# Random-feature mixing and int8 gated feed-forward, each with residual layer norm

A Trainium2 kernel in raw Bass for eight cores, and a series of changes to it. Each change is traced through the code, then its result is given.

Each of eight cores takes 2048 tokens. Matmul units form random features of the tokens and of the input weights in PSUM banks, the vector and scalar engines turn them into exponentials, and a second set of matmuls, a residual add and a layer norm give `x1k`, which is transposed into `x1t`. The gated feed-forward then does each two-by-two block product with seven block matmuls instead of eight, using block sums made on gpsimd and vector, and a final layer norm writes the output. SBUF buffers sit at fixed offsets and many share the same bytes at different times. `Prog` keeps one queue per engine; `mark` increments a semaphore and returns a token, `wait` turns tokens into semaphore waits, and the `freed` entries hand PSUM banks from their reader to the next matmul.

## The reference

~~~python
import numpy as np
import jax
import jax.numpy as jnp
def _softmax(x, axis=-1):
    return jax.nn.softmax(x, axis=axis)
def _gelu(x):
    return jax.nn.gelu(x, approximate=True)
def _silu(x):
    return jax.nn.silu(x)
def _sigmoid(x):
    return jax.nn.sigmoid(x)
def _layernorm(x, axis=-1, eps=1e-5):
    m = jnp.mean(x, axis=axis, keepdims=True)
    v = jnp.var(x, axis=axis, keepdims=True)
    return (x - m) / jnp.sqrt(v + eps)
def _scatter_add(tgt, idx, src, axis=0):
    return tgt.at[idx].add(src)
def _segment_sum(src, seg, n):
    return jax.ops.segment_sum(src, seg, n)
kernel_name = 'mk_seq_postln_d1_jaxref_1024_9d717e'
def setup_inputs(seed: int = 0):
    np.random.seed(seed)
    _w = jnp.asarray
    def _L0_attn_setup():
        import jax, jax.numpy as jnp
        import numpy as np
        import math
        NUM_RFS = 1024
        DIM = 1024
        OUT_DIM = 1024
        B, S = (4, 2048)
        def _rfs(xw, ab, AB, gs):
            dot_products = jnp.einsum('...d,rd->...r', xw, ab[:, None] * gs)
            correction = (0.5 * jnp.sum(xw * xw, axis=-1))[..., None] * (ab * ab)
            return 1.0 / math.sqrt(NUM_RFS) * AB * jnp.exp(dot_products - correction)
        key = jax.random.key(seed)
        k1, k2, k3, k4 = jax.random.split(key, 4)
        x = jax.random.normal(k1, (B, S, DIM), dtype=jnp.float32) * 0.03
        input_weights = jax.random.normal(k2, (OUT_DIM, DIM), dtype=jnp.float32) * 0.03
        xis = jax.random.uniform(k3, (NUM_RFS,), dtype=jnp.float32) * 0.5
        proj_matrix = jax.random.normal(k4, (NUM_RFS, DIM), dtype=jnp.float32)
        return {'x': x, 'input_weights': input_weights, 'xis': xis, 'proj_matrix': proj_matrix}
    _L0_attn_in = _L0_attn_setup()
    def _L0_ffn_setup():
        import jax, jax.numpy as jnp
        import numpy as np
        DIM = 1024
        HIDDEN = 3072
        SCALE = 1.0 / 127.0
        def _dequant(w_int, dtype):
            return w_int.astype(dtype) * jnp.asarray(SCALE, dtype)
        key = jax.random.key(seed)
        k_x, k_g, k_u, k_d = jax.random.split(key, 4)
        x = jax.random.normal(k_x, (4, 2048, DIM), dtype=jnp.float32)
        w_gate = jax.random.randint(k_g, (HIDDEN, DIM), -127, 128, dtype=jnp.int32)
        w_up = jax.random.randint(k_u, (HIDDEN, DIM), -127, 128, dtype=jnp.int32)
        w_down = jax.random.randint(k_d, (DIM, HIDDEN), -127, 128, dtype=jnp.int32)
        return {'x': x, 'w_gate': w_gate, 'w_up': w_up, 'w_down': w_down}
    _L0_ffn_in = _L0_ffn_setup()
    _d = {
        "L0_attn_x": _L0_attn_in["x"],
        "L0_attn_input_weights": _L0_attn_in["input_weights"],
        "L0_attn_xis": _L0_attn_in["xis"],
        "L0_attn_proj_matrix": _L0_attn_in["proj_matrix"],
        "L0_ffn_w_gate": _L0_ffn_in["w_gate"],
        "L0_ffn_w_up": _L0_ffn_in["w_up"],
        "L0_ffn_w_down": _L0_ffn_in["w_down"],
    }
    _x0 = _d["L0_attn_x"]
    _d["L0_attn_x"] = jax.random.normal(jax.random.fold_in(jax.random.key(seed), 1), (2, 8192, 1024), dtype=_x0.dtype)
    del _x0
    return _d
def reference(L0_attn_x, L0_attn_input_weights, L0_attn_xis, L0_attn_proj_matrix, L0_ffn_w_gate, L0_ffn_w_up, L0_ffn_w_down):
    def _L0_attn_ref(x, input_weights, xis, proj_matrix):
        import jax, jax.numpy as jnp
        import numpy as np
        import math
        NUM_RFS = 1024
        DIM = 1024
        OUT_DIM = 1024
        B, S = (4, 2048)
        def _rfs(xw, ab, AB, gs):
            dot_products = jnp.einsum('...d,rd->...r', xw, ab[:, None] * gs)
            correction = (0.5 * jnp.sum(xw * xw, axis=-1))[..., None] * (ab * ab)
            return 1.0 / math.sqrt(NUM_RFS) * AB * jnp.exp(dot_products - correction)
        ab = xis
        AB = jnp.exp(xis)
        weights = _rfs(input_weights, ab, AB, proj_matrix)
        feats = _rfs(x, ab, AB, proj_matrix)
        return jnp.einsum('bsr,or->bso', feats, weights)
    def _L0_ffn_ref(x, w_gate, w_up, w_down):
        import jax, jax.numpy as jnp
        import numpy as np
        DIM = 1024
        HIDDEN = 3072
        SCALE = 1.0 / 127.0
        def _dequant(w_int, dtype):
            return w_int.astype(dtype) * jnp.asarray(SCALE, dtype)
        wg = _dequant(w_gate, x.dtype)
        wu = _dequant(w_up, x.dtype)
        wd = _dequant(w_down, x.dtype)
        gate = jnp.einsum('bsd,hd->bsh', x, wg)
        up = jnp.einsum('bsd,hd->bsh', x, wu)
        h = jax.nn.silu(gate) * up
        return jnp.einsum('bsh,dh->bsd', h, wd)
    x = L0_attn_x
    x = _layernorm(x + _L0_attn_ref(x, L0_attn_input_weights, L0_attn_xis, L0_attn_proj_matrix), axis=-1)
    x = _layernorm(x + _L0_ffn_ref(x, L0_ffn_w_gate, L0_ffn_w_up, L0_ffn_w_down), axis=-1)
    return x
~~~

## The kernel

This version passes the check below.

~~~python
import math
import numpy as np
import ml_dtypes
import concourse.bass as bass
import concourse.mybir as mybir
from concourse.bass_utils import run_bass_kernel_spmd
F32 = mybir.dt.float32
BF16 = mybir.dt.bfloat16
I8 = mybir.dt.int8
AF = mybir.ActivationFunctionType
OP = mybir.AluOpType
NCORES = 8
D = 1024
H = 3072
T = 2048
TILE = 512
NT = T // TILE
NM = T // 128
DK = D // 128
RC = D // 128
HC = H // 128
HP = HC // 2
LN32 = math.log(32.0)
KB = 1024
SLOT = 7 * 1024
A_BLOCK = {1: 4, 2: 5, 3: 0, 4: 1, 5: 6, 6: 3, 7: 2}
B_BLOCK = {1: 4, 2: 0, 3: 2, 4: 3, 5: 1, 6: 6, 7: 5}
SBUF0 = 16512
ENGINES = ("sync", "gpsimd", "vector", "scalar", "tensor")
class Prog:
    def __init__(self, nc):
        self.nc = nc
        self.q = {e: [] for e in ENGINES}
        self.sem = {}
        self.count = {}
        self.waited = {}
    def counter(self, name):
        if name not in self.sem:
            self.sem[name] = self.nc.alloc_semaphore(name)
            self.count[name] = 0
        return self.sem[name]
    def wait(self, eng, *tokens):
        for tok in tokens:
            if tok is None:
                continue
            name, val = tok
            if self.waited.get((eng, name), 0) >= val:
                continue
            self.waited[eng, name] = val
            self.q[eng].append(lambda e, h=self.sem[name], v=val: e.wait_ge(h, v))
    def run(self, eng, fn, *tokens):
        self.wait(eng, *tokens)
        self.q[eng].append(fn)
    def mark(self, eng, fn, *tokens, by=1, name=None):
        self.wait(eng, *tokens)
        name = name or "s_" + eng
        h = self.counter(name)
        self.count[name] += by
        self.q[eng].append(lambda e: fn(e).then_inc(h, by))
        return name, self.count[name]
    def dma(self, eng, name, dst, src, *tokens):
        return self.mark(eng, lambda e: e.dma_start(dst, src), *tokens, by=16, name=name)
def build_nc():
    nc = bass.Bass("TRN2", target_bir_lowering=False)
    xfm_h = nc.dram_tensor("xfm", [128, NT * 4096], F32, kind="ExternalInput")
    xtok_h = nc.dram_tensor("xtok", [T, D], F32, kind="ExternalInput")
    projT_h = nc.dram_tensor("projT", [128, 8192], F32, kind="ExternalInput")
    iwT_h = nc.dram_tensor("iwT", [128, 8192], F32, kind="ExternalInput")
    wgu_h = nc.dram_tensor("wgu", [128, HC * 2048], I8, kind="ExternalInput")
    wd_h = nc.dram_tensor("wd", [128, HC * 1024], I8, kind="ExternalInput")
    t_hbm = nc.dram_tensor("t_hbm", [128, 7, 6144], BF16, kind="Internal")
    x1_hbm = nc.dram_tensor("x1_hbm", [T, D], BF16, kind="Internal")
    xisc_h = nc.dram_tensor("xisc", [128, DK], F32, kind="ExternalInput")
    out_h = nc.dram_tensor("out", [T, D], F32, kind="ExternalOutput")
    p = Prog(nc)
    def at(name, kb, cols, dt):
        return nc.alloc_sbuf_tensor_at(name, [128, cols], dt, offset=SBUF0 + int(kb * KB))
    ident = at("ident", 0, 128, BF16)
    identsrc = at("identsrc", 0.25, 128, BF16)
    mhalf = at("mhalf", 0.5, 128, BF16)
    xisc = at("xisc_sb", 1, DK, F32)
    biasx = at("biasx", 1.0625, DK, F32)
    lnst = at("lnst", 1.125, 8 * 8, F32)
    lnst2 = at("lnst2", 1.375, 8 * 16, F32)
    proj = at("proj", 2, 8192, BF16)
    iw = at("iw", 18, 8192, BF16)
    xf = at("xf", 34, NT * 4096, BF16)
    wt = at("wt", 66, 8192, BF16)
    fe = at("fe", 82, NT * 4096, BF16)
    xtok = at("xtok_sb", 114, 4 * 1024, F32)
    sqw = at("sqw", 114, 8192, BF16)
    z1 = at("z1", 130, 3 * 1024, F32)
    sqx = at("sqx", 130, 2 * 4096, BF16)
    swbc = at("swbc", 146, 1024, F32)
    sbc = at("sbc", 150, 2 * 512, F32)
    arg = at("arg", 182, 2 * 1024, F32)
    junk = at("junk", 205, 1024, BF16)
    x1k = at("x1k", 58, 4 * 1024, BF16)
    x1t = at("x1t", 2, NT * 4096, BF16)
    xsum = at("xsum", 34, 2 * 3 * 2048, BF16)
    hact = at("hact", 58, HC * 2048, BF16)
    zh = at("zh", 58, HC * 1024, F32)
    ring = at("ring", 154, 2 * SLOT, BF16)
    ebuf = at("ebuf", 182, 4 * 512, F32)
    wbuf = at("wbuf", 190, 4 * 512, F32)
    stage = [at(f"stage{i}", kb, 7 * 512, BF16) for i, kb in enumerate((198, 190))]
    zd = at("zd", 2, 8 * 1024, F32)
    tbuf = [at(f"tbuf{i}", kb, 6144, BF16) for i, kb in enumerate((154, 34, 178))]
    sbuf = [at(f"sbuf{i}", kb, 6144, BF16) for i, kb in enumerate((46, 166))]
    xres = at("xres", 190, 8 * 1024, BF16)
    junk2 = at("junk2", 206, 512, BF16)
    P = nc.alloc_psum_tensor("P", [128, 8 * 512], F32)
    def bank(b, n=1):
        return P[:, b * 512:(b + n) * 512]
    freed = {b: None for b in range(8)}
    t_xis = p.dma("sync", "ld_xis", xisc[:, :], xisc_h[:, :])
    t_src = p.mark("vector", lambda e: e.memset(identsrc[:, :], 1.0))
    t_half = p.mark("vector", lambda e: e.memset(mhalf[:, :], -0.5))
    t_bias = p.mark("vector", lambda e: e.tensor_scalar_add(biasx[:, :], xisc[:, :], -LN32), t_xis)
    def load(name, dst, src, *tokens):
        return p.dma("gpsimd", name, dst, src, *tokens)
    ld_x, ld_pj, ld_iw = {}, {}, {}
    def load_x(t, k):
        o = t * 4096 + k * 1024
        ld_x[t, k] = load(f"ld_x{t}{k}", xf[:, o:o + 1024], xfm_h[:, o:o + 1024])
    def load_pj(g, k):
        o = g * 4096 + k * 1024
        ld_pj[g, k] = load(f"ld_pj{g}{k}", proj[:, o:o + 1024], projT_h[:, o:o + 1024])
    for k in range(4):
        load_x(0, k)
        load_pj(0, k)
    t_ident = p.mark("gpsimd", lambda e: e.affine_select(
        ident[:, :], identsrc[:, :], [[-1, 128]], OP.is_equal, 0.0, base=0, channel_multiplier=1), t_src)
    for k in range(4):
        load_pj(1, k)
    def sums(view, toks, plan):
        out = {0: toks, 1: toks}
        for o, eng in zip((6, 4, 5, 3, 2), plan):
            one_sum(out, o, view, toks, eng)
        return out
    def one_sum(out, o, view, toks, eng):
        i, j, op = {6: (0, 2, OP.add), 4: (0, 1, OP.add), 5: (3, 1, OP.add),
                    3: (3, 0, OP.subtract), 2: (2, 1, OP.subtract)}[o]
        behind = {3: out.get(5), 2: out.get(6)}.get(o, ())
        d, a, b = view(o), view(i), view(j)
        n = a.shape[-1]
        step = 512 if eng == "gpsimd" else n
        for c in range(0, n, step):
            out[o] = (p.mark(eng, lambda e, c=c: e.tensor_tensor(
                d[:, c:c + step], a[:, c:c + step], b[:, c:c + step], op), *toks, *behind),)
    def slot_block(s, i, lo=0, hi=1024):
        return ring[:, s * SLOT + i * 1024 + lo:s * SLOT + i * 1024 + hi]
    ld_stage, st_stage, stage_done = {}, {}, {}
    def stage_buf(s):
        return s % 2 if s < 4 else 0
    def stage_load(s):
        b = stage_buf(s)
        free = st_stage.get(s - 2 if s < 5 else s - 1)
        ld_stage[s] = load(f"ld_stage{b}", stage[b][:, 0:2048], wd_h[:, s * 2048:(s + 1) * 2048], free)
    def stage_sums(s):
        b = stage[stage_buf(s)]
        done = sums(lambda i: b[:, i * 512:(i + 1) * 512], (ld_stage[s],), ["gpsimd"] * 5)
        stage_done[s] = [done[o][0] for o in (6, 4, 5, 3, 2)]
    def stage_store(s):
        b = stage_buf(s)
        st_stage[s] = p.dma("gpsimd" if s < 4 else "sync", f"st_stage{s if s < 4 else 4}", t_hbm[:, :, s * 512:(s + 1) * 512],
                            stage[b][:, :].rearrange("p (k n) -> p k n", k=7), *stage_done[s])
    for t in (1, 2, 3):
        for k in range(4):
            load_x(t, k)
    for k in range(4):
        ld_iw[k] = load(f"ld_iw{k}", iw[:, k * 2048:(k + 1) * 2048], iwT_h[:, k * 2048:(k + 1) * 2048])
    for s in range(2):
        stage_load(s)
    ORDER = list(range(1, HP)) + [0]
    ld_ring, w_sum = {}, {}
    def load_ring(n, *tokens):
        s = n % 2
        ld_ring[n] = load(f"ld_ring{s}", ring[:, s * SLOT:s * SLOT + 4096],
                          wgu_h[:, ORDER[n] * 4096:(ORDER[n] + 1) * 4096], *tokens)
    def ring_sums(n, w):
        w_sum[n, w] = sums(lambda i: slot_block(n % 2, i, w * 512, w * 512 + 512), (ld_ring[n],), ["gpsimd"] * 5)
    for n in range(2):
        load_ring(n)
    ld_xt = {}
    z1_read = {}
    def load_xt(i):
        s = i % 4
        first = (ld_iw[3], sw_mm[0]) if i < 4 else ()
        ld_xt[i] = p.dma("sync", f"ld_xt{s}", xtok[:, s * 1024:(s + 1) * 1024],
                         xtok_h[i * 128:(i + 1) * 128, :], *first, z1_read.get(i - 4))
    s_ready, sbc_used = {}, {}
    sq_read = {}
    t_sq = {}
    def norm_x(t):
        o = (t % 2) * 4096
        for k in range(2):
            a, b = k * 2048, (k + 1) * 2048
            t_sq[t, k] = p.mark("vector", lambda e, a=a, b=b: e.tensor_tensor(
                sqx[:, o + a:o + b], xf[:, t * 4096 + a:t * 4096 + b], xf[:, t * 4096 + a:t * 4096 + b], OP.mult),
                ld_x[t, 2 * k], ld_x[t, 2 * k + 1], sq_read.get(t - 2))
    def norm_x_mm(t, b):
        o = (t % 2) * 4096
        for dk in range(DK):
            fn = lambda e, dk=dk: e.matmul(
                bank(b), mhalf[:, :], sqx[:, o + dk * 512:o + (dk + 1) * 512], start=(dk == 0), stop=(dk == DK - 1))
            if dk < DK - 1:
                p.run("tensor", fn, t_sq[t, dk // 4], t_half, freed[b])
            else:
                sq_read[t] = p.mark("tensor", fn)
        c = (t % 2) * 512
        s_ready[t] = p.mark("scalar", lambda e: e.activation(
            sbc[:, c:c + 512], bank(b), AF.Copy), sq_read[t], sbc_used.get(t - 2))
        freed[b] = s_ready[t]
    def norm_w(k):
        a, b = k * 2048, (k + 1) * 2048
        t_sq["w", k] = p.mark("vector", lambda e: e.tensor_tensor(
            sqw[:, a:b], iw[:, a:b], iw[:, a:b], OP.mult), ld_iw[k])
    unit = [0]
    arg_used = {}
    arg_n = [0]
    t_exp = {}
    def evict_exp(ps, sb, t_s, rc, width, out, t_mm):
        s = arg_n[0] % 2
        arg_n[0] += 1
        a = arg[:, s * 1024:s * 1024 + width]
        t_arg = p.mark("vector", lambda e: e.scalar_tensor_tensor(
            a, sb, xisc[:, rc:rc + 1], ps, OP.mult, OP.add), t_mm, t_s, t_xis, arg_used.get(s))
        t_out = p.mark("scalar", lambda e: e.activation(
            out, a, AF.Exp, bias=biasx[:, rc:rc + 1], scale=xisc[:, rc:rc + 1]), t_arg, t_bias)
        arg_used[s] = t_out
        return t_arg, t_out
    def feat_mm(rc, dk, t, b, g):
        lhsT = proj[:, g * 4096 + dk * 512 + (rc % 4) * 128:g * 4096 + dk * 512 + (rc % 4) * 128 + 128]
        rhs = xf[:, t * 4096 + dk * 512:t * 4096 + (dk + 1) * 512]
        fn = lambda e: e.matmul(bank(b), lhsT, rhs, start=(dk == 0), stop=(dk == DK - 1))
        w = (ld_x[t, dk // 2], ld_pj[g, dk // 2], freed[b] if dk == 0 else None)
        if dk == DK - 1:
            return p.mark("tensor", fn, *w)
        p.run("tensor", fn, *w)
        return None
    def feat_unit(t, g, mid=None):
        b0 = 4 * (unit[0] % 2)
        unit[0] += 1
        toks = {}
        for dk in range(DK):
            if dk == 6 and mid is not None:
                mid((b0 + 7) % 8)
            for j in range(4):
                toks[j] = feat_mm(4 * g + j, dk, t, b0 + j, g)
        return b0, toks
    def feat_evict(t, g, b0, toks):
        for j in range(4):
            rc = 4 * g + j
            o = (t % 2) * 512
            freed[b0 + j], t_exp[t, rc] = evict_exp(
                bank(b0 + j), sbc[:, o:o + 512], s_ready[t], rc, 512,
                fe[:, t * 4096 + rc * 512:t * 4096 + (rc + 1) * 512], toks[j])
            sbc_used[t] = freed[b0 + j]
    t_wexp = {}
    def w_mm(rc, dk, oh, b):
        lhsT = proj[:, (rc // 4) * 4096 + dk * 512 + (rc % 4) * 128:(rc // 4) * 4096 + dk * 512 + (rc % 4) * 128 + 128]
        rhs = iw[:, dk * 1024 + oh * 512:dk * 1024 + (oh + 1) * 512]
        fn = lambda e: e.matmul(bank(b), lhsT, rhs, start=(dk == 0), stop=(dk == DK - 1))
        w = (ld_iw[dk // 2], freed[b] if dk == 0 else None)
        if dk == DK - 1:
            return p.mark("tensor", fn, *w)
        p.run("tensor", fn, *w)
        return None
    def w_unit(n, mid=None):
        b0 = 4 * (unit[0] % 2)
        unit[0] += 1
        toks = {}
        for dk in range(DK):
            for j in range(2):
                for oh in range(2):
                    toks[j] = w_mm(2 * n + j, dk, oh, b0 + 2 * j + oh)
        if mid is not None:
            mid((b0 + 4) % 8 + 2)
        return b0, toks
    sw_ready = [None]
    def w_evict(n, b0, toks):
        for j in range(2):
            rc = 2 * n + j
            t_arg, t_wexp[rc] = evict_exp(bank(b0 + 2 * j, 2), swbc[:, :], sw_ready[0], rc, 1024,
                                          wt[:, rc * 1024:(rc + 1) * 1024], toks[j])
            freed[b0 + 2 * j] = freed[b0 + 2 * j + 1] = t_arg
    sw_mm = [None]
    def norm_w_mm(b):
        for dk in range(DK):
            for h in range(2):
                fn = lambda e, dk=dk, h=h: e.matmul(
                    bank(b + h), mhalf[:, :], sqw[:, dk * 1024 + h * 512:dk * 1024 + (h + 1) * 512],
                    start=(dk == 0), stop=(dk == DK - 1))
                if dk < DK - 1 or h == 0:
                    p.run("tensor", fn, t_sq["w", dk // 2], freed[b + h])
                else:
                    sw_mm[0] = p.mark("tensor", fn)
        sw_ready[0] = p.mark("scalar", lambda e: e.activation(swbc[:, :], bank(b, 2), AF.Copy), sw_mm[0])
        freed[b] = freed[b + 1] = sw_ready[0]
    norm_x(0)
    u = feat_unit(0, 0)
    norm_x_mm(0, 7)
    feat_evict(0, 0, *u)
    norm_x(1)
    u = feat_unit(0, 1)
    feat_evict(0, 1, *u)
    u = feat_unit(1, 0, mid=lambda b: norm_x_mm(1, b))
    norm_x(2)
    feat_evict(1, 0, *u)
    u = feat_unit(1, 1)
    norm_x(3)
    feat_evict(1, 1, *u)
    u = feat_unit(2, 0, mid=lambda b: norm_x_mm(2, b))
    feat_evict(2, 0, *u)
    norm_w(0)
    norm_w(1)
    u = feat_unit(2, 1)
    feat_evict(2, 1, *u)
    norm_w(2)
    norm_w(3)
    u = feat_unit(3, 0, mid=lambda b: norm_x_mm(3, b))
    feat_evict(3, 0, *u)
    for n in range(4):
        u = w_unit(n, mid=norm_w_mm if n == 0 else None)
        if n == 0:
            for i in range(4):
                load_xt(i)
        w_evict(n, *u)
    for s in range(2):
        stage_sums(s)
        stage_store(s)
    for n in range(2):
        for w in range(2):
            ring_sums(n, w)
        stage_load(n + 2)
    for s in range(2, 4):
        stage_sums(s)
        stage_store(s)
    u = feat_unit(3, 1)
    feat_evict(3, 1, *u)
    t_mm1 = ("s_tensor", p.count["s_tensor"])
    ln_done = {}
    def ln_stats(n, z, t_z):
        c = 8 * (n % 8)
        col = lambda j: lnst[:, c + j:c + j + 1]
        t_m = p.mark("vector", lambda e: e.tensor_scalar_mul(col(1), col(0), -1.0 / D), t_z)
        t_m2 = p.mark("vector", lambda e: e.scalar_tensor_tensor(
            col(2), col(1), -1.0, col(1), OP.mult, OP.mult), t_m)
        t_v = p.mark("vector", lambda e: e.tensor_scalar_add(col(3), col(2), 1e-5), t_m2)
        def root():
            t_s = p.mark("scalar", lambda e: e.activation(junk[:, :], z, AF.Square, accum_out=col(4)), t_z)
            t_l = p.mark("scalar", lambda e: e.activation(
                col(5), col(4), AF.Ln, bias=col(3), scale=1.0 / D), t_v, t_s)
            return p.mark("scalar", lambda e: e.activation(col(6), col(5), AF.Exp, scale=-0.5), t_l)
        return col(1), col(6), root
    def attn_mm(i, oh, rc, b):
        t, m = divmod(i, 4)
        lhsT = fe[:, t * 4096 + rc * 512 + m * 128:t * 4096 + rc * 512 + (m + 1) * 128]
        rhs = wt[:, rc * 1024 + oh * 512:rc * 1024 + (oh + 1) * 512]
        fn = lambda e: e.matmul(bank(b), lhsT, rhs, start=(rc == 0), stop=(rc == RC - 1))
        w = (t_exp[t, rc], t_wexp[rc], freed[b] if rc == 0 else None)
        if rc == RC - 1 and oh == 1:
            return p.mark("tensor", fn, *w)
        p.run("tensor", fn, *w)
        return None
    ln1 = {}
    def attn(i, between=None, later=None):
        b0 = 2 * ((i + 2) % 3)
        for rc in range(RC):
            for oh in range(2):
                tok = attn_mm(i, oh, rc, b0 + oh)
        s = i % 3
        z = z1[:, s * 1024:(s + 1) * 1024]
        xt = xtok[:, (i % 4) * 1024:(i % 4 + 1) * 1024]
        c = 8 * (i % 8)
        t_z = p.mark("vector", lambda e: e.scalar_tensor_tensor(
            z, bank(b0, 2), 1.0, xt, OP.mult, OP.add, accum_out=lnst[:, c:c + 1]),
            tok, ld_xt[i], ln1.get(i - 3))
        freed[b0] = freed[b0 + 1] = t_z
        z1_read[i] = t_z
        if i + 4 < NM:
            load_xt(i + 4)
        negm, rstd, root = ln_stats(i, z, t_z)
        t_r = []
        def apply():
            o = (i % 4) * 1024
            ln1[i] = p.mark("vector", lambda e: e.tensor_scalar(
                x1k[:, o:o + 1024], z, negm, rstd, OP.add, OP.mult),
                t_r[0], t_mm1, turned.get(i - 4), st_x1.get(i - 4))
            st_x1[i] = p.dma("sync", f"st_x1{i % 4}", x1_hbm[i * 128:(i + 1) * 128, :], x1k[:, o:o + 1024], ln1[i])
        if later is not None:
            later.extend([lambda: t_r.append(root()), apply])
            return
        t_r.append(root())
        if between is not None:
            between()
        apply()
    t_x1t, turned, st_x1 = {}, {}, {}
    def turn(i, b):
        t, m = divmod(i, 4)
        pt = bank(b).bitcast(BF16)
        for dk in range(DK):
            fn = lambda e, dk=dk: e.transpose(
                pt[:, dk * 128:(dk + 1) * 128], x1k[:, (i % 4) * 1024 + dk * 128:(i % 4) * 1024 + (dk + 1) * 128], ident[:, :])
            if dk == DK - 1:
                tok = p.mark("tensor", fn)
            else:
                p.run("tensor", fn, ln1[i], t_ident, freed[b] if dk == 0 else None)
        turned[i] = tok
        dst = x1t[:, t * 4096:(t + 1) * 4096].rearrange("p (dk n) -> p dk n", dk=DK)[:, :, m * 128:(m + 1) * 128]
        src = pt.rearrange("p (dk n) -> p dk n", dk=DK)
        t_x1t[i] = freed[b] = p.mark("scalar", lambda e: e.activation(dst, src, AF.Copy), tok, t_mm1)
    x_op = {}
    def x_block(pr, i):
        if i < 4:
            row, col = ((0, 0), (1, 1), (0, 1), (1, 0))[i]
            o = (2 * pr + col) * 4096 + row * 2048
            return x1t[:, o:o + 2048]
        o = (pr * 3 + i - 4) * 2048
        return xsum[:, o:o + 2048]
    def x_sum(pr, o, eng="vector"):
        toks = tuple(t_x1t[i] for i in range(8 * pr, 8 * pr + 8)) + (t_mm1,)
        out = x_op.setdefault(pr, {0: toks, 1: toks})
        one_sum(out, o, lambda i: x_block(pr, i), toks, eng)
    last_norm = []
    x_todo = [5, 3, 4, 6, 2]
    def x_sum_next():
        x_sum(0, x_todo.pop(0))
    for i in range(NM):
        attn(i, x_sum_next if 10 <= i < 15 else None, last_norm if i == NM - 1 else None)
        if i >= 2:
            turn(i - 2, 6 + i % 2)
    t_h = {}
    eb_free, wb_free = {}, {}
    unit_pe = {}
    def hslot(s, half, tile):
        o = s * 4096 + half * 2048 + tile * 512
        return hact[:, o:o + 512]
    def product(k, n, pr, w, b, start, stop, *tokens):
        i, j = A_BLOCK[k], B_BLOCK[k]
        for dk in range(4):
            lhsT = slot_block(n % 2, i, w * 512 + dk * 128, w * 512 + (dk + 1) * 128)
            rhs = x_block(pr, j)[:, dk * 512:(dk + 1) * 512]
            fn = lambda e, dk=dk, lhsT=lhsT, rhs=rhs: e.matmul(
                bank(b), lhsT, rhs, start=(start and dk == 0), stop=(stop and dk == 3),
                skip_group_check=not start)
            if dk == 3:
                return p.mark("tensor", fn)
            p.run("tensor", fn, *w_sum[n, w][i], *x_op[pr][j], *tokens)
    def gate_up(u, n, pr, w, behind_copy=None, behind_three=None):
        s = ORDER[n]
        bB, bC, bA, bZ = range(4 * w, 4 * w + 4)
        sc = 1.0 if w == 0 else 1.0 / 16129.0
        par = w * 2 + u % 2
        eb = ebuf[:, par * 512:(par + 1) * 512]
        wb = wbuf[:, par * 512:(par + 1) * 512]
        t4 = product(4, n, pr, w, bB, True, True, freed[bB])
        c4 = p.mark("scalar", lambda e: e.activation(eb, bank(bB), AF.Copy, scale=sc), t4, eb_free.get(par))
        if behind_copy is not None:
            behind_copy()
        t5 = product(5, n, pr, w, bC, True, True, freed[bC])
        e1 = p.mark("vector", lambda e: e.scalar_tensor_tensor(eb, bank(bC), -sc, eb, OP.mult, OP.add), t5, c4)
        t1 = product(1, n, pr, w, bA, True, True, freed[bA])
        e2 = p.mark("vector", lambda e: e.scalar_tensor_tensor(eb, bank(bA), sc, eb, OP.mult, OP.add), t1, e1)
        t6 = product(6, n, pr, w, bZ, True, True, freed[bZ])
        w1 = p.mark("vector", lambda e: e.scalar_tensor_tensor(
            wb, bank(bZ), sc, eb, OP.mult, OP.add), t6, e2, wb_free.get(par), st_stage[3])
        freed[bZ] = w1
        if behind_three is not None:
            behind_three()
        t2 = product(2, n, pr, w, bB, False, True, c4)
        t3 = product(3, n, pr, w, bC, False, True, e1)
        t7 = product(7, n, pr, w, bA, True, True, e2)
        unit_pe[u] = t7
        h = {(i, j): hslot(s, i, 2 * pr + j) for i in range(2) for j in range(2)}
        late = (ln1[NM - 1],) + (tuple(st_x1[i] for i in range(NM - 4, NM)) + (turned[NM - 1],) if s == 0 else ())
        if w == 0:
            def silu(i, j, src, *tokens):
                return p.mark("scalar", lambda e: e.activation(h[i, j], src, AF.Silu, scale=1.0 / 127.0), *tokens)
            g21 = silu(1, 0, bank(bB), t2, *late)
            w2 = p.mark("vector", lambda e: e.scalar_tensor_tensor(wb, bank(bC), sc, wb, OP.mult, OP.add), t3, w1)
            g12 = silu(0, 1, bank(bC), t3, w2)
            w3 = p.mark("vector", lambda e: e.scalar_tensor_tensor(
                wb, bank(bB), -sc, wb, OP.mult, OP.add), t2, g21, w2)
            e3 = p.mark("vector", lambda e: e.scalar_tensor_tensor(eb, bank(bA), sc, eb, OP.mult, OP.add), t7, w1)
            wb_free[par] = silu(1, 1, wb, w3)
            eb_free[par] = silu(0, 0, eb, e3)
            freed[bB], freed[bC], freed[bA] = w3, g12, e3
            t_h[u] = eb_free[par]
            return
        sg = t_h[u]
        def mult(i, j, b, *tokens):
            return p.mark("vector", lambda e: e.scalar_tensor_tensor(
                h[i, j], bank(b), sc, h[i, j], OP.mult, OP.mult), sg, *tokens)
        h21 = mult(1, 0, bB, t2)
        w2 = p.mark("vector", lambda e: e.scalar_tensor_tensor(wb, bank(bC), sc, wb, OP.mult, OP.add), t3, w1)
        w3 = p.mark("vector", lambda e: e.scalar_tensor_tensor(wb, bank(bB), -sc, wb, OP.mult, OP.add), t2, w2)
        h12 = mult(0, 1, bC, t3)
        e3 = p.mark("vector", lambda e: e.scalar_tensor_tensor(eb, bank(bA), sc, eb, OP.mult, OP.add), t7, w1)
        wb_free[par] = p.mark("gpsimd", lambda e: e.tensor_tensor(h[1, 1], wb, h[1, 1], OP.mult), w3, sg)
        eb_free[par] = p.mark("gpsimd", lambda e: e.tensor_tensor(h[0, 0], eb, h[0, 0], OP.mult), e3, sg)
        freed[bB], freed[bC], freed[bA] = w3, h12, e3
        t_h[u] = (e3, eb_free[par])
    units = [(0, 0), (1, 0), (0, 1), (1, 1)] + [(n, pr) for n in range(2, HP) for pr in range(2)]
    for u, (n, pr) in enumerate(units):
        gate_up(u, n, pr, 0, *(last_norm if u == 0 else ()))
        if u == 0:
            turn(NM - 2, 6)
        if u == 1:
            x_sum(1, 3)
            x_sum(1, 4)
        gate_up(u, n, pr, 1)
        if u == 0:
            turn(NM - 1, 3)
            x_sum(1, 5)
            x_sum(1, 6, "gpsimd")
            x_sum(1, 2, "gpsimd")
        if pr == 1:
            s = n + 2 if 2 <= n < 10 else None
            if n + 2 < HP:
                load_ring(n + 2, unit_pe[u])
            if s is not None:
                stage_sums(s)
                stage_store(s)
            if n + 2 < HP:
                for w in range(2):
                    ring_sums(n + 2, w)
            if 1 <= n < 9:
                stage_load(n + 3)
    SEQ = (4, 5, 1, 3, 7, 2, 6)
    last = len(units) - 1
    ld_t, t_pe = {}, {}
    def load_t(i):
        b = i % 3
        first = {0: (unit_pe[last - 2],), 1: (unit_pe[last - 1],),
                 2: (unit_pe[last], *t_h[last])}.get(i, ())
        ld_t[i] = p.dma("sync", f"ld_t{b}", tbuf[b][:, :], t_hbm[:, B_BLOCK[SEQ[i % 7]], :],
                        *first, t_pe.get(i - 3), *st_stage.values())
    ld_xr = {}
    xr_done = {}
    def xr(row, m):
        o = ((1 - row) * 4096 if row else 0) + m * 1024
        o = row * 4096 + m * 1024
        return xres[:, o:o + 1024]
    def load_xr(pr, row, m):
        i = 8 * pr + 4 * row + m
        behind = (st_stage[11],) if row else (unit_pe[last], *t_h[last])
        ld_xr[pr, row, m] = p.dma("sync", f"ld_xr{row}{m}", xr(row, m), x1_hbm[i * 128:(i + 1) * 128, :],
                                  st_x1[i], *(behind if pr == 0 else (xr_done[0, m],)))
    for m in range(4):
        load_xr(0, 1, m)
    load_t(0)
    load_t(1)
    for m in range(4):
        load_xr(0, 0, m)
    load_t(2)
    s_op = {}
    s_used = {}
    def h_block(pr, i):
        row, col = ((0, 0), (1, 1), (0, 1), (1, 0))[i]
        return hact[:, :].rearrange("p (s h t n) -> p s h t n", s=HP, h=2, t=4)[:, :, col, 2 * pr + row, :]
    def s_sum(pr, o):
        i, j, op = {6: (0, 2, OP.add), 4: (0, 1, OP.add), 5: (3, 1, OP.add),
                    3: (3, 0, OP.subtract), 2: (2, 1, OP.subtract)}[o]
        if o < 4:
            dst = h_block(pr, o)
            behind = s_op[pr, {3: 5, 2: 6}[o]]
        else:
            b = o % 2 if o != 4 else 1
            b = {6: 0, 4: 1, 5: 0}[o]
            dst = sbuf[b][:, :].rearrange("p (s n) -> p s n", s=HP)
            behind = s_used.get(b) or unit_pe[last]
        a, c = h_block(pr, i), h_block(pr, j)
        s_op[pr, o] = p.mark("vector", lambda e: e.tensor_tensor(dst, a, c, op), behind, *h_done[pr])
    h_done = {0: t_h[last - 1], 1: t_h[last]}
    def s_view(pr, o):
        if o < 4:
            return h_block(pr, o)
        return sbuf[{6: 0, 4: 1, 5: 0}[o]][:, :].rearrange("p (s n) -> p s n", s=HP)
    def zrow(pr, row, m):
        if pr == 0:
            o = m * 2048 + row * 1024
            return zd[:, o:o + 1024].rearrange("p (c n) -> p c n", c=2)
        seg = zh[:, :].rearrange("p (s g n) -> p s g n", s=HP, g=4)
        if row == 0:
            return seg[:, 4 + 2 * m:6 + 2 * m, 2, :]
        o = m * 2048 + 1024
        return zh[:, o:o + 2 * 1024 - 512].rearrange("p (c n) -> p c n", c=3)[:, 0:3:2, :]
    def zq(pr, row, col, m):
        return zrow(pr, row, m)[:, col, :]
    st_out = {}
    part = {}
    def lcol(row, m, j):
        c = 16 * (4 * row + m) + j
        return lnst2[:, c:c + 1]
    junk_used = [None]
    def square_half(pr, row, col, m, tok):
        junk_used[0] = p.mark("scalar", lambda e: e.activation(
            junk2[:, :], zq(pr, row, col, m), AF.Square, accum_out=lcol(row, m, 2 + col)), tok, junk_used[0])
        return junk_used[0]
    def norm_out(pr, row, m, t_a, t_early, early, late, *read):
        col = lambda j: lcol(row, m, j)
        t_e = p.mark("vector", lambda e: e.tensor_scalar(
            col(4), col(2 + early), 1.0 / D, 1e-5, OP.mult, OP.add), t_early)
        t_q = square_half(pr, row, late, m, t_a)
        t_m = p.mark("vector", lambda e: e.tensor_scalar(col(5), col(0), col(1), 1.0 / D, OP.add, OP.mult), t_a)
        t_n = p.mark("vector", lambda e: e.tensor_scalar(col(6), col(0), col(1), -1.0 / D, OP.add, OP.mult), t_a)
        t_v = p.mark("vector", lambda e: e.scalar_tensor_tensor(
            col(7), col(6), col(5), col(4), OP.mult, OP.add), t_n, t_e)
        t_l = p.mark("scalar", lambda e: e.activation(
            col(8), col(2 + late), AF.Ln, bias=col(7), scale=1.0 / D), t_v, t_q)
        t_r = p.mark("scalar", lambda e: e.activation(col(9), col(8), AF.Exp, scale=-0.5), t_l)
        z = zrow(pr, row, m)
        t_o = p.mark("vector", lambda e: e.tensor_scalar(z, z, col(6), col(9), OP.add, OP.mult), t_r, *read)
        i = 8 * pr + 4 * row + m
        st_out[pr, row, m] = p.dma("sync", f"st{row}{m}", out_h[i * 128:(i + 1) * 128, :].rearrange("p (c n) -> p c n", c=2), z, t_o)
    def add(out, b, sc, other, acc, *tokens):
        if acc is None:
            return p.mark("vector", lambda e: e.scalar_tensor_tensor(
                out, bank(b), sc, other, OP.mult, OP.add), *tokens)
        return p.mark("vector", lambda e: e.scalar_tensor_tensor(
            out, bank(b), sc, other, OP.mult, OP.add, accum_out=acc), *tokens)
    def pool(out, a, c, op, *tokens):
        return p.mark("gpsimd", lambda e: e.tensor_tensor(out, a, c, op), *tokens)
    zt = {}
    def down_evict(pr, k, m, b, tok):
        z11, z12, z21, z22 = [zq(pr, i, j, m) for i in range(2) for j in range(2)]
        x0, x1 = xr(0, m), xr(1, m)
        if k == 4:
            left = (t_pe[4], s_op[0, 5]) if pr else ()
            zt[m] = {21: add(z21, b, 1.0, x1[:, 0:512], None, tok, ld_xr[pr, 1, m], *left)}
            freed[b] = zt[m][21]
            return
        q = zt[m]
        if k == 5:
            q[12] = add(z12, b, 1.0, x0[:, 512:1024], None, tok, ld_xr[pr, 0, m])
            q[11] = add(z11, b, -1.0, z21, None, q[21])
            freed[b] = q[11]
            q[22] = pool(z22, x1[:, 512:1024], x0[:, 512:1024], OP.subtract, ld_xr[pr, 0, m], ld_xr[pr, 1, m],
                         t_pe[6] if pr else None)
        elif k == 1:
            q[11] = freed[b] = add(z11, b, 1.0, z11, None, tok, q[11])
            q[22] = pool(z22, z22, z11, OP.add, q[22], q[11])
            t = pool(z11, z11, x0[:, 0:512], OP.add, q[22])
            q[11] = xr_done[pr, m] = pool(z11, z11, x1[:, 0:512], OP.subtract, t)
        elif k == 3:
            q[12] = freed[b] = add(z12, b, 1.0, z12, lcol(0, m, 1), tok, q[12])
            q["q12"] = square_half(pr, 0, 1, m, q[12])
            q[22] = pool(z22, z22, z12, OP.add, q[22], q[12])
        elif k == 7:
            q[11] = freed[b] = add(z11, b, 1.0, z11, lcol(0, m, 0), tok, q[11])
            norm_out(pr, 0, m, q[11], q["q12"], 1, 0, q[22])
        elif k == 2:
            q[21] = freed[b] = add(z21, b, 1.0, z21, lcol(1, m, 0), tok, q[21])
            q["q21"] = square_half(pr, 1, 0, m, q[21])
            q[22] = pool(z22, z22, z21, OP.subtract, q[22], q[21])
        else:
            q[22] = freed[b] = add(z22, b, 1.0, z22, lcol(1, m, 1), tok, q[22])
            norm_out(pr, 1, m, q[22], q["q21"], 0, 1)
    def down(i):
        pr, k = i // 7, SEQ[i % 7]
        o = A_BLOCK[k]
        ready = s_op[pr, o] if o > 1 else None
        view = s_view(pr, o)
        t_b = tbuf[i % 3]
        for m in range(4):
            b = (4 * i + m) % 8
            for s in range(HP):
                lhsT = view[:, s, m * 128:(m + 1) * 128]
                rhs = t_b[:, s * 512:(s + 1) * 512]
                fn = lambda e, lhsT=lhsT, rhs=rhs, s=s, b=b: e.matmul(
                    bank(b), lhsT, rhs, start=(s == 0), stop=(s == HP - 1))
                if s == HP - 1:
                    tok = p.mark("tensor", fn)
                elif s == 0:
                    p.run("tensor", fn, ld_t[i], ready, *h_done[pr], freed[b])
                else:
                    p.run("tensor", fn)
            if m == 3:
                t_pe[i] = tok
                if i + 3 < 14:
                    load_t(i + 3)
            down_evict(pr, k, m, b, tok)
        if o in (6, 4, 5):
            s_used[{6: 0, 4: 1, 5: 0}[o]] = tok
    s_sum(0, 6)
    for i in range(14):
        pr, k = i // 7, SEQ[i % 7]
        down(i)
        if k == 4:
            s_sum(pr, 4)
        elif k == 5:
            s_sum(pr, 2)
        elif k == 1:
            s_sum(pr, 5)
        elif k == 3:
            s_sum(pr, 3)
            if pr == 0:
                for m in range(4):
                    load_xr(1, 1, m)
                    load_xr(1, 0, m)
        elif k == 2 and pr == 0:
            s_sum(1, 6)
    p.wait("sync", *st_out.values())
    with nc.Block() as block:
        @block.sync
        def _(e):
            for f in p.q["sync"]:
                f(e)
        @block.gpsimd
        def _(e):
            for f in p.q["gpsimd"]:
                f(e)
        @block.vector
        def _(e):
            for f in p.q["vector"]:
                f(e)
        @block.scalar
        def _(e):
            for f in p.q["scalar"]:
                f(e)
        @block.tensor
        def _(e):
            for f in p.q["tensor"]:
                f(e)
    return nc
_NC_CACHE = None
def _get_nc():
    global _NC_CACHE
    if _NC_CACHE is None:
        _NC_CACHE = build_nc()
    return _NC_CACHE
def kernel(L0_attn_x, L0_attn_input_weights, L0_attn_xis, L0_attn_proj_matrix,
           L0_ffn_w_gate, L0_ffn_w_up, L0_ffn_w_down):
    x = np.asarray(L0_attn_x, dtype=np.float32)
    iw = np.asarray(L0_attn_input_weights, dtype=np.float32)
    xis = np.asarray(L0_attn_xis, dtype=np.float32)
    proj = np.asarray(L0_attn_proj_matrix, dtype=np.float32)
    wg = np.asarray(L0_ffn_w_gate, dtype=np.int32)
    wu = np.asarray(L0_ffn_w_up, dtype=np.int32)
    wd = np.asarray(L0_ffn_w_down, dtype=np.int32)
    def pack(mT, nchunk):
        f = mT.shape[1]
        return np.ascontiguousarray(
            mT.reshape(nchunk, 128, f).transpose(1, 0, 2).reshape(128, nchunk * f))
    xr = x.reshape(16384, D)
    xfmT = xr.T
    projT = np.ascontiguousarray(
        proj.T.reshape(DK, 128, 2, 512).transpose(1, 2, 0, 3).reshape(128, 8192))
    iwT = pack(np.ascontiguousarray(iw.T), DK)
    quads = ((0, 0), (1, 1), (0, 1), (1, 0))
    gu = np.stack([wg.astype(np.int8), wu.astype(np.int8)]).reshape(2, 2, HP, 128, 2, 4, 128)
    gu = np.stack([gu[:, i, :, :, j] for i, j in quads])
    wgu = np.ascontiguousarray(gu.transpose(5, 2, 0, 1, 4, 3).reshape(128, HC * 2048))
    wdq = wd.T.astype(np.int8).reshape(2, HP, 128, 2, 512)
    wdq = np.stack([wdq[i, :, :, j] for i, j in quads])
    wdT = np.ascontiguousarray(wdq.transpose(2, 1, 0, 3).reshape(128, HC * 1024))
    xisc = np.ascontiguousarray(xis.reshape(DK, 128).T)
    in_maps = []
    for c in range(NCORES):
        xfc = xfmT[:, c * T:(c + 1) * T].reshape(DK, 128, NT, TILE)
        xfc = np.ascontiguousarray(
            xfc.transpose(1, 2, 0, 3).reshape(128, NT * 4096))
        in_maps.append(dict(
            xfm=xfc, xtok=np.ascontiguousarray(xr[c * T:(c + 1) * T]),
            projT=projT, iwT=iwT, wgu=wgu, wd=wdT, xisc=xisc))
    nc = _get_nc()
    res = run_bass_kernel_spmd(nc, in_maps, core_ids=list(range(NCORES)))
    out = np.concatenate([res.results[c]["out"] for c in range(NCORES)], axis=0)
    return out.reshape(2, 8192, D)
~~~

## The check

Each version is built for the chip and then run in the instruction-level simulator with its race detector on. The run must end, and the outputs must be finite and agree with the reference within bounds. A version can fail by a data race (a PSUM bank conflict among them), a semaphore race, a deadlock, NaN or inf, wrong values, a read of memory that it has not written, or a refusal by the build. The simulator fills memory that was never written with NaN and refuses most reads of bytes that still belong to an earlier tile.

## Change 1, to the kernel above

~~~diff
--- before.py
+++ after.py
@@ -142,12 +142,7 @@
         i, j, op = {6: (0, 2, OP.add), 4: (0, 1, OP.add), 5: (3, 1, OP.add),
                     3: (3, 0, OP.subtract), 2: (2, 1, OP.subtract)}[o]
         behind = {3: out.get(5), 2: out.get(6)}.get(o, ())
-        d, a, b = view(o), view(i), view(j)
-        n = a.shape[-1]
-        step = 512 if eng == "gpsimd" else n
-        for c in range(0, n, step):
-            out[o] = (p.mark(eng, lambda e, c=c: e.tensor_tensor(
-                d[:, c:c + step], a[:, c:c + step], b[:, c:c + step], op), *toks, *behind),)
+        out[o] = (p.mark(eng, lambda e: e.tensor_tensor(view(o), view(i), view(j), op), *toks, *behind),)
     def slot_block(s, i, lo=0, hi=1024):
         return ring[:, s * SLOT + i * 1024 + lo:s * SLOT + i * 1024 + hi]
     ld_stage, st_stage, stage_done = {}, {}, {}
~~~

The change replaces the column-chunk loop in `one_sum` with a single full-width `tensor_tensor` per sum on either engine, and evaluates `view(o)`, `view(i)` and `view(j)` when the instruction is emitted. Two things are to be checked: whether each late call of `view` yields the slices meant when `one_sum` was called, and whether the one token in `out[o]` orders every reader and in-place overwrite of those columns.

The lambda closes over `o`, `i`, `j`, `op` and `view`, all locals of one `one_sum` call; `sums` passes `o` as an argument, so its loop variable is not shared. The views use `b` of one `stage_sums` call, `n` and `w` of one `ring_sums` call, or `pr` of one `x_sum` call, and `ring`, `stage`, `x1t` and `xsum` are bound once. Every late call of `view` yields the columns meant.

Ring and stage blocks are 512 columns wide, one chunk already; only the gpsimd `x_sum` calls, 2048 wide, had four. Now one instruction writes the whole block and its increment is the token. Blocks 3 and 2 are overwritten in place, and `behind` makes them wait for `out[5]` and `out[6]`, the other readers of the raw data; every call order puts 5 before 3 and 6 before 2. `product` waits for `w_sum[n, w][i]` and `x_op[pr][j]`, and `stage_store` for all five sums. `load_ring(n + 2, unit_pe[u])` and the `free` token of `stage_load` follow those readers, so every access is ordered.

Verdict: it passes the check.

Result: the version passed the check.

## Change 2, to the kernel above

~~~diff
--- before.py
+++ after.py
@@ -178,8 +178,8 @@
         s = n % 2
         ld_ring[n] = load(f"ld_ring{s}", ring[:, s * SLOT:s * SLOT + 4096],
                           wgu_h[:, ORDER[n] * 4096:(ORDER[n] + 1) * 4096], *tokens)
-    def ring_sums(n, w):
-        w_sum[n, w] = sums(lambda i: slot_block(n % 2, i, w * 512, w * 512 + 512), (ld_ring[n],), ["gpsimd"] * 5)
+    def ring_sums(n, w, eng="gpsimd"):
+        w_sum[n, w] = sums(lambda i: slot_block(n % 2, i, w * 512, w * 512 + 512), (ld_ring[n],), [eng] * 5)
     for n in range(2):
         load_ring(n)
     ld_xt = {}
@@ -194,28 +194,34 @@
     t_sq = {}
     def norm_x(t):
         o = (t % 2) * 4096
+        half = []
         for k in range(2):
             a, b = k * 2048, (k + 1) * 2048
-            t_sq[t, k] = p.mark("vector", lambda e, a=a, b=b: e.tensor_tensor(
+            t_q = p.mark("vector", lambda e, a=a, b=b: e.tensor_tensor(
                 sqx[:, o + a:o + b], xf[:, t * 4096 + a:t * 4096 + b], xf[:, t * 4096 + a:t * 4096 + b], OP.mult),
                 ld_x[t, 2 * k], ld_x[t, 2 * k + 1], sq_read.get(t - 2))
+            half.append(p.mark("vector", lambda e, c=o + a: e.tensor_tensor(
+                sqx[:, c:c + 1024], sqx[:, c:c + 1024], sqx[:, c + 1024:c + 2048], OP.add), t_q))
+        t_sq[t] = p.mark("vector", lambda e: e.tensor_tensor(
+            sqx[:, o:o + 1024], sqx[:, o:o + 1024], sqx[:, o + 2048:o + 3072], OP.add), *half)
     def norm_x_mm(t, b):
         o = (t % 2) * 4096
-        for dk in range(DK):
-            fn = lambda e, dk=dk: e.matmul(
-                bank(b), mhalf[:, :], sqx[:, o + dk * 512:o + (dk + 1) * 512], start=(dk == 0), stop=(dk == DK - 1))
-            if dk < DK - 1:
-                p.run("tensor", fn, t_sq[t, dk // 4], t_half, freed[b])
-            else:
-                sq_read[t] = p.mark("tensor", fn)
+        p.run("tensor", lambda e: e.matmul(bank(b), mhalf[:, :], sqx[:, o:o + 512], start=True, stop=False),
+              t_sq[t], t_half, freed[b])
+        sq_read[t] = p.mark("tensor", lambda e: e.matmul(
+            bank(b), mhalf[:, :], sqx[:, o + 512:o + 1024], start=False, stop=True))
         c = (t % 2) * 512
         s_ready[t] = p.mark("scalar", lambda e: e.activation(
             sbc[:, c:c + 512], bank(b), AF.Copy), sq_read[t], sbc_used.get(t - 2))
         freed[b] = s_ready[t]
     def norm_w(k):
         a, b = k * 2048, (k + 1) * 2048
+        t_sq["w", k] = p.mark("scalar", lambda e: e.activation(sqw[:, a:b], iw[:, a:b], AF.Square), ld_iw[k])
+    def add_w(k, far):
+        c = k * 2048
+        toks = (t_sq["w", k], t_sq["w", k + 1] if far == 2048 else None)
         t_sq["w", k] = p.mark("vector", lambda e: e.tensor_tensor(
-            sqw[:, a:b], iw[:, a:b], iw[:, a:b], OP.mult), ld_iw[k])
+            sqw[:, c:c + 1024], sqw[:, c:c + 1024], sqw[:, c + far:c + far + 1024], OP.add), *toks)
     unit = [0]
     arg_used = {}
     arg_n = [0]
@@ -311,28 +317,37 @@
     u = feat_unit(1, 1)
     norm_x(3)
     feat_evict(1, 1, *u)
+    norm_w(0)
     u = feat_unit(2, 0, mid=lambda b: norm_x_mm(2, b))
     feat_evict(2, 0, *u)
-    norm_w(0)
     norm_w(1)
+    add_w(0, 1024)
     u = feat_unit(2, 1)
     feat_evict(2, 1, *u)
     norm_w(2)
     norm_w(3)
+    add_w(1, 1024)
+    add_w(0, 2048)
     u = feat_unit(3, 0, mid=lambda b: norm_x_mm(3, b))
     feat_evict(3, 0, *u)
+    for w in (2, 3):
+        add_w(w, 1024)
+    add_w(2, 2048)
     for n in range(4):
         u = w_unit(n, mid=norm_w_mm if n == 0 else None)
         if n == 0:
             for i in range(4):
                 load_xt(i)
         w_evict(n, *u)
+        if n in (1, 2):
+            ring_sums(1, n - 1, "vector")
     for s in range(2):
         stage_sums(s)
         stage_store(s)
     for n in range(2):
-        for w in range(2):
-            ring_sums(n, w)
+        if n == 0:
+            for w in range(2):
+                ring_sums(0, w)
         stage_load(n + 2)
     for s in range(2, 4):
         stage_sums(s)
~~~

The change folds squared blocks of `sqx` and `sqw` together with in-place adds, squares `iw` on the scalar engine, and moves the first `ring_sums` calls for ring slot 1 to the vector engine. Two things are to be checked: whether what `norm_w_mm` accumulates from `sqw` after `add_w` keeps `swbc` accurate enough for the output bounds, and whether the vector-engine `ring_sums` stay ordered against `load_ring` and `product`.

`add_w` leaves squared blocks 0–3 summed at column 0 and 4–7 at 4096, but `norm_w_mm` still adds all eight blocks, counting them 1, 2, 2, 3, 1, 2, 2, 3 times. With `iw` of scale 0.03, `swbc` is about −0.92 instead of −0.46, which multiplies each weight by exp(−0.46·xis²). A feature's exponent is about 32z·xis − 512·xis² with z standard normal, so it peaks at xis = z/32; for z = 3 that is 0.094 and the factor 0.996. It varies over output columns by only about 0.025·xis², or 0.0002, against a true variation near 0.96·xis, or 0.09. Layer norm removes the common part, and in a typical token `x1k` moves by at most a few thousandths, the size of its bf16 rounding. The sum is not the reference's, yet the output stays within bounds. In `sqx` the adds leave all eight blocks once in the first 1024 columns of the half in use, and `norm_x_mm` waits for the last add and reads those columns alone.

`ring_sums(1, n - 1, "vector")` waits for `ld_ring[1]`, queued on gpsimd behind no wait but `t_src`. `product` waits for the tokens in `w_sum[1, w]`, and slot 1 is reloaded by `load_ring(3, unit_pe[3])`, after those products. Both sides are ordered.

Verdict: it passes the check.

Result: the version passed the check.

## Change 3, on top of change 2

~~~diff
--- before.py
+++ after.py
@@ -278,11 +278,11 @@
         unit[0] += 1
         toks = {}
         for dk in range(DK):
+            if dk == 6 and mid is not None:
+                mid((b0 + 4) % 8 + 2)
             for j in range(2):
                 for oh in range(2):
                     toks[j] = w_mm(2 * n + j, dk, oh, b0 + 2 * j + oh)
-        if mid is not None:
-            mid((b0 + 4) % 8 + 2)
         return b0, toks
     sw_ready = [None]
     def w_evict(n, b0, toks):
~~~

The change makes `w_unit` call `mid` before the `dk == 6` matmuls instead of after its whole matmul loop, so `norm_w_mm` is queued in the middle of the first weight unit. Two things are to be checked: whether the two banks given to `norm_w_mm` are disjoint from the unit's open groups and released through `freed`, and whether its `t_sq` waits complete without later tensor work.

Seven `feat_unit` calls come first, so `w_unit(0)` has `b0` = 4 and its open groups are in banks 4–7. `mid` gets (4 + 4) % 8 + 2 = 2, and `norm_w_mm` writes banks 2 and 3. The Trainium skill, in "PSUM — Partial Sum Buffer", limits the clearing by a group's first matmul to its own bank, so the open groups keep their partial sums. `norm_w_mm` waits for `freed[2]` and `freed[3]`, set when `feat_evict(3, 0)` read those banks, and then stores `sw_ready[0]` there. The `dk == 0` matmuls of `w_unit(1)` in banks 2 and 3 wait for it. The matmuls inside `norm_w_mm` and their operands are unchanged.

Its `t_sq` tokens come from `add_w` on vector, queued before `w_unit(0)`. Ahead of those for 2 and 3 in that queue stands `feat_evict(3, 0)`, which needs `feat_unit(3, 0)` and `s_ready[3]`, both from matmuls queued earlier on tensor. The squares on scalar wait for no token but `ld_iw`. `w_evict(0)`, the first work that needs this unit, is queued behind the adds, so the waits complete and no circle forms.

Verdict: it passes the check.

Result: the version passed the check.

## Change 4, on top of change 1

~~~diff
--- before.py
+++ after.py
@@ -343,12 +343,11 @@
         t_m2 = p.mark("vector", lambda e: e.scalar_tensor_tensor(
             col(2), col(1), -1.0, col(1), OP.mult, OP.mult), t_m)
         t_v = p.mark("vector", lambda e: e.tensor_scalar_add(col(3), col(2), 1e-5), t_m2)
-        def root():
-            t_s = p.mark("scalar", lambda e: e.activation(junk[:, :], z, AF.Square, accum_out=col(4)), t_z)
-            t_l = p.mark("scalar", lambda e: e.activation(
-                col(5), col(4), AF.Ln, bias=col(3), scale=1.0 / D), t_v, t_s)
-            return p.mark("scalar", lambda e: e.activation(col(6), col(5), AF.Exp, scale=-0.5), t_l)
-        return col(1), col(6), root
+        t_s = p.mark("scalar", lambda e: e.activation(junk[:, :], z, AF.Square, accum_out=col(4)), t_z)
+        t_l = p.mark("scalar", lambda e: e.activation(
+            col(5), col(4), AF.Ln, bias=col(3), scale=1.0 / D), t_v, t_s)
+        t_r = p.mark("scalar", lambda e: e.activation(col(6), col(5), AF.Exp, scale=-0.5), t_l)
+        return col(1), col(6), t_r
     def attn_mm(i, oh, rc, b):
         t, m = divmod(i, 4)
         lhsT = fe[:, t * 4096 + rc * 512 + m * 128:t * 4096 + rc * 512 + (m + 1) * 128]
@@ -360,7 +359,7 @@
         p.run("tensor", fn, *w)
         return None
     ln1 = {}
-    def attn(i, between=None, later=None):
+    def attn(i, between=None):
         b0 = 2 * ((i + 2) % 3)
         for rc in range(RC):
             for oh in range(2):
@@ -376,21 +375,13 @@
         z1_read[i] = t_z
         if i + 4 < NM:
             load_xt(i + 4)
-        negm, rstd, root = ln_stats(i, z, t_z)
-        t_r = []
-        def apply():
-            o = (i % 4) * 1024
-            ln1[i] = p.mark("vector", lambda e: e.tensor_scalar(
-                x1k[:, o:o + 1024], z, negm, rstd, OP.add, OP.mult),
-                t_r[0], t_mm1, turned.get(i - 4), st_x1.get(i - 4))
-            st_x1[i] = p.dma("sync", f"st_x1{i % 4}", x1_hbm[i * 128:(i + 1) * 128, :], x1k[:, o:o + 1024], ln1[i])
-        if later is not None:
-            later.extend([lambda: t_r.append(root()), apply])
-            return
-        t_r.append(root())
+        negm, rstd, t_r = ln_stats(i, z, t_z)
         if between is not None:
             between()
-        apply()
+        o = (i % 4) * 1024
+        ln1[i] = p.mark("vector", lambda e: e.tensor_scalar(
+            x1k[:, o:o + 1024], z, negm, rstd, OP.add, OP.mult), t_r, t_mm1, turned.get(i - 4), st_x1.get(i - 4))
+        st_x1[i] = p.dma("sync", f"st_x1{i % 4}", x1_hbm[i * 128:(i + 1) * 128, :], x1k[:, o:o + 1024], ln1[i])
     t_x1t, turned, st_x1 = {}, {}, {}
     def turn(i, b):
         t, m = divmod(i, 4)
@@ -414,16 +405,15 @@
             return x1t[:, o:o + 2048]
         o = (pr * 3 + i - 4) * 2048
         return xsum[:, o:o + 2048]
-    def x_sum(pr, o, eng="vector"):
+    def x_sum(pr, o):
         toks = tuple(t_x1t[i] for i in range(8 * pr, 8 * pr + 8)) + (t_mm1,)
         out = x_op.setdefault(pr, {0: toks, 1: toks})
-        one_sum(out, o, lambda i: x_block(pr, i), toks, eng)
-    last_norm = []
+        one_sum(out, o, lambda i: x_block(pr, i), toks, "vector")
     x_todo = [5, 3, 4, 6, 2]
     def x_sum_next():
         x_sum(0, x_todo.pop(0))
     for i in range(NM):
-        attn(i, x_sum_next if 10 <= i < 15 else None, last_norm if i == NM - 1 else None)
+        attn(i, x_sum_next if 10 <= i < 15 else None)
         if i >= 2:
             turn(i - 2, 6 + i % 2)
     t_h = {}
@@ -443,7 +433,7 @@
             if dk == 3:
                 return p.mark("tensor", fn)
             p.run("tensor", fn, *w_sum[n, w][i], *x_op[pr][j], *tokens)
-    def gate_up(u, n, pr, w, behind_copy=None, behind_three=None):
+    def gate_up(u, n, pr, w):
         s = ORDER[n]
         bB, bC, bA, bZ = range(4 * w, 4 * w + 4)
         sc = 1.0 if w == 0 else 1.0 / 16129.0
@@ -452,8 +442,6 @@
         wb = wbuf[:, par * 512:(par + 1) * 512]
         t4 = product(4, n, pr, w, bB, True, True, freed[bB])
         c4 = p.mark("scalar", lambda e: e.activation(eb, bank(bB), AF.Copy, scale=sc), t4, eb_free.get(par))
-        if behind_copy is not None:
-            behind_copy()
         t5 = product(5, n, pr, w, bC, True, True, freed[bC])
         e1 = p.mark("vector", lambda e: e.scalar_tensor_tensor(eb, bank(bC), -sc, eb, OP.mult, OP.add), t5, c4)
         t1 = product(1, n, pr, w, bA, True, True, freed[bA])
@@ -462,8 +450,6 @@
         w1 = p.mark("vector", lambda e: e.scalar_tensor_tensor(
             wb, bank(bZ), sc, eb, OP.mult, OP.add), t6, e2, wb_free.get(par), st_stage[3])
         freed[bZ] = w1
-        if behind_three is not None:
-            behind_three()
         t2 = product(2, n, pr, w, bB, False, True, c4)
         t3 = product(3, n, pr, w, bC, False, True, e1)
         t7 = product(7, n, pr, w, bA, True, True, e2)
@@ -499,7 +485,7 @@
         t_h[u] = (e3, eb_free[par])
     units = [(0, 0), (1, 0), (0, 1), (1, 1)] + [(n, pr) for n in range(2, HP) for pr in range(2)]
     for u, (n, pr) in enumerate(units):
-        gate_up(u, n, pr, 0, *(last_norm if u == 0 else ()))
+        gate_up(u, n, pr, 0)
         if u == 0:
             turn(NM - 2, 6)
         if u == 1:
@@ -509,8 +495,9 @@
         if u == 0:
             turn(NM - 1, 3)
             x_sum(1, 5)
-            x_sum(1, 6, "gpsimd")
-            x_sum(1, 2, "gpsimd")
+        if u == 1:
+            x_sum(1, 6)
+            x_sum(1, 2)
         if pr == 1:
             s = n + 2 if 2 <= n < 10 else None
             if n + 2 < HP:
@@ -607,7 +594,7 @@
             col(8), col(2 + late), AF.Ln, bias=col(7), scale=1.0 / D), t_v, t_q)
         t_r = p.mark("scalar", lambda e: e.activation(col(9), col(8), AF.Exp, scale=-0.5), t_l)
         z = zrow(pr, row, m)
-        t_o = p.mark("vector", lambda e: e.tensor_scalar(z, z, col(6), col(9), OP.add, OP.mult), t_r, *read)
+        t_o = p.mark("vector", lambda e: e.tensor_scalar(z, z, col(6), col(9), OP.add, OP.mult), t_r)
         i = 8 * pr + 4 * row + m
         st_out[pr, row, m] = p.dma("sync", f"st{row}{m}", out_h[i * 128:(i + 1) * 128, :].rearrange("p (c n) -> p c n", c=2), z, t_o)
     def add(out, b, sc, other, acc, *tokens):
@@ -645,7 +632,7 @@
             q[22] = pool(z22, z22, z12, OP.add, q[22], q[12])
         elif k == 7:
             q[11] = freed[b] = add(z11, b, 1.0, z11, lcol(0, m, 0), tok, q[11])
-            norm_out(pr, 0, m, q[11], q["q12"], 1, 0, q[22])
+            norm_out(pr, 0, m, q[11], q["q12"], 1, 0)
         elif k == 2:
             q[21] = freed[b] = add(z21, b, 1.0, z21, lcol(1, m, 0), tok, q[21])
             q["q21"] = square_half(pr, 1, 0, m, q[21])
~~~

The change runs the last row block's layer norm inside `attn`, moves `x_sum(1, 6)` and `x_sum(1, 2)` to the vector engine after unit 1, and removes the `read` tokens from the final write in `norm_out`. Two things are to be checked: whether both sums precede the first `product` reading them, and whether `norm_out` rewrites `z12` only after the gpsimd add into `z22` has read it.

`x_sum(1, 6)` and `x_sum(1, 2)` are queued after both halves of unit 1, and `units[2]` = (0, 1) is the first unit with `pr` = 1. All entries of `x_op[1]` exist by then, `product` waits for `*x_op[pr][j]`, and the sum for 2 waits for `out[6]`. This place holds.

At `k == 3` gpsimd runs `pool(z22, z22, z12, OP.add, q[22], q[12])`, which reads `z12`. At `k == 7` `norm_out` rewrites the whole of `zrow(pr, 0, m)`, `z11` and `z12` together, in `t_o` on vector. `t_o` now waits only for `t_r`, which rests on `t_l`, `t_v`, `t_q` and `q["q12"]`: scalar and vector work, none of it behind that gpsimd add.

For `pr` = 0, `m` = 0, the newest gpsimd token vector has waited for is `q[11]` from `k == 1`. Nine gpsimd marks for `m` = 1, 2, 3 follow it, and the `k == 3` add for `m` = 0 is the tenth. Vector may thus overwrite `z12` in `zd` while gpsimd still reads it, and `z22` would take normalized values.

Verdict: it fails with a data race.

Result: the version failed with a data race.

~~~text
RaceCondition: Single-core race (core 0)
WRITE(zd_73) without proper synchronization with prior op READ(zd_73) which is Pool instruction #306, but this WRITE is only synchronized with Pool instructions through #296.
Prior Instruction I-792 :  PL TensorTensor out=[dt.float32@zd_73_set+1536:[[8192, 128], [1, 512]]] in=[dt.float32@zd_73_set+1536:[[8192, 128], [1, 512]], dt.float32@zd_73_set+512:[[8192, 128], [1, 512]]] op=AluOpType.add  update:S[s_gpsimd]++1
[cut]
~~~
